# A change to a kernel

A Trainium2 kernel in raw Bass. Each change is traced through the code before it is run; then its result is given, and at the end why.

## The inputs

From the reference program:

~~~python
kernel_name = 'mk_xattn_ffn_d4_seqx_r4_6c7928'
~~~

The reference program's inputs, by name, type and shape:

~~~text
x: float32 [8, 256, 256]
ctx_1024: float32 [8, 77, 256]
fside_BxSxS2_0: float32 [8, 256, 77]
mask_BxS2_ik0: int32 [8, 77]
mask_BxS2_if0: int32 [8, 77]
L0_xattn_w_q: float32 [256, 256]
L0_xattn_b_q: float32 [256]
L0_xattn_w_k: float32 [256, 256]
L0_xattn_b_k: float32 [256]
L0_xattn_w_v: float32 [256, 256]
L0_xattn_b_v: float32 [256]
L0_xattn_w_o: float32 [256, 256]
L0_xattn_b_o: float32 [256]
L0_ffn_W_r: float32 [256, 256]
L0_ffn_W_k: float32 [256, 256]
L0_ffn_W_v: float32 [256, 256]
L0_ffn_mu_r: float32 [256]
L0_ffn_mu_k: float32 [256]
L1_ffn_w_router: float32 [8, 256]
L1_ffn_w1: float32 [8, 256, 352]
L1_ffn_w2: float32 [8, 352, 256]
L1_ffn_w3: float32 [8, 256, 352]
L2_xattn_W: float32 [256, 256]
L2_xattn_b: float32 [256]
L2_ffn_gate_w: float32 [8, 256]
L2_ffn_shared_gate: float32 [512, 256]
L2_ffn_shared_up: float32 [512, 256]
L2_ffn_shared_down: float32 [256, 512]
L2_ffn_r_gate: float32 [8, 512, 256]
L2_ffn_r_up: float32 [8, 512, 256]
L2_ffn_r_down: float32 [8, 256, 512]
L3_xattn_Wq: float32 [256, 256]
L3_xattn_Wk: float32 [256, 256]
L3_xattn_Wv: float32 [256, 256]
L3_xattn_Wo: float32 [256, 256]
L3_ffn_weight_int8: int8 [256, 256]
L3_ffn_weight_scale: float32 [256, 1]
L3_ffn_bias: float32 [256]
~~~

## The kernel

This version passes the check below. Parts that the changes do not touch are left out, as marked.

~~~python
from contextlib import ExitStack
import numpy as np
import concourse.bass as bass
import concourse.mybir as mybir
F32 = mybir.dt.float32
BF16 = mybir.dt.bfloat16
I32 = mybir.dt.int32
I8 = mybir.dt.int8
U32 = mybir.dt.uint32
ALU = mybir.AluOpType
ACT = mybir.ActivationFunctionType
AX = mybir.AxisListType
P = 128
B, S, D = 8, 256, 256
SK = 77
DH = 16
G = D // P
HG = P // DH
T = S // P
NT = B * T
UNITS = G * T
# ... lines 22 to 27 left out
KW = HG * SK
# ... lines 29 to 34 left out
def at_most(n, limit):
    return min(n, limit) if isinstance(n, int) else n
def after(engine, semaphore, count):
    if not isinstance(count, int) or count > 0:
        engine.wait_ge(semaphore, count)
def software_pipeline(engine, body, slots, depth, warm, batches=B):
# ... lines 41 to 49 left out
def build(nc, a):
    with ExitStack() as ctx:
        def sb(name, shape, dt=F32):
            return ctx.enter_context(nc.sbuf_tensor(name, shape, dt))
        def sem(name):
            return ctx.enter_context(nc.semaphore(name))
        X = sb("X", [P, NT, D])
        XT = sb("XT", [P, B, G, S + 1])
        ctxT = sb("ctxT", [P, G, B * SK])
        W = sb("W", [P, 4, G, D])
# ... lines 60 to 65 left out
        vecs = sb("vecs", [P, 6, G])
        rows = sb("rows", [P, 2, D])
# ... lines 68 to 90 left out
        VP = sb("VP", [P, G, CHUNKS, 2 * DH])
# ... lines 92 to 99 left out
        BIASf, MASKF, KTf, KBDf, SCf, PNf, PTf, QTf, OTf = carve(
            (NT * SK, B * SK, G * B * SK, G * KW, 2 * KW, 2 * PW, (CHUNKS + 1) * P, G * S, G * S))
# ... lines 102 to 104 left out
        BIAS = BIASf.rearrange("p (n k) -> p n k", n=NT)
# ... lines 106 to 111 left out
        QT = QTf.rearrange("p (g s) -> p g s", g=G)
# ... lines 113 to 115 left out
        tAf, tBf, xrf, xkf, kreluf, ksqf, rsigf, rvf = carve((G * S,) * 8)
# ... lines 117 to 119 left out
        ctxSf, gelf = carve((G * SK, S))
# ... lines 121 to 130 left out
        LTf, tri, ones, hotf, takenf, countf, wholef, tilesf, pastf, iota_f, iota_p, owner, slotff, pickedf = carve(
            (S, P, P, 2 * NT * E, NT * E, 4 * NT * E, E * NT, 4 * E, (2 * NT + E - 1) * E, 2 * NT + E - 1, NT,
             2 * NT + E - 1, 2 * NT, 2 * NT * E))
        LTs = LTf[0:E]
        hot, picked = (f.rearrange("p (k t e) -> p k t e", k=2, e=E) for f in (hotf, pickedf))
        taken = takenf.rearrange("p (t e) -> p t e", e=E)
        count = countf.rearrange("p (k t e) -> p k t e", k=4, e=E)
        whole = wholef.rearrange("p (e t) -> p e t", e=E)
        tiles_of = tilesf.rearrange("p (k e) -> p k e", e=E)
        past = pastf.rearrange("p (i e) -> p i e", e=E)
        slot_f = slotff.rearrange("p (k t) -> p k t", k=2)
        W8f, WBf, QAf, QBf, QIf, R1f = carve((G * D, G * D, G * S, G * S, G * S, G * S))
        W8 = W8f.bitcast(I8)[:, 0:G * D]
        WBF = WBf.bitcast(BF16)[:, 0:G * D].rearrange("p (g n) -> p g n", g=G)
        QI = QIf.bitcast(BF16)[:, 0:G * S].rearrange("p (g s) -> p g s", g=G)
        QA, QB, R1 = map(halves, (QAf, QBf, R1f))
        PS = ctx.enter_context(nc.psum_tensor("PS", [P, 8, 512], F32))
        BANK_PT, BANK_OT, BANK_X = 4, 6, 7
        transposed = PS[:, BANK_PT:BANK_PT + 2].rearrange("p u n -> p (u n)")
        PT_PSUM = transposed[:, 0:(CHUNKS + 1) * P]
        VL_PSUM = PS[0:HG * LEFT, BANK_X, 0:D]
        x_loaded = sem("x_loaded"); ctx_loaded = sem("ctx_loaded"); small_loaded = sem("small_loaded")
        w_loaded = sem("w_loaded"); moe_loaded = sem("moe_loaded"); mask_loaded = sem("mask_loaded")
        last_loaded = sem("last_loaded"); const_ready = sem("const_ready"); stage_done = sem("stage_done")
        kt_psum = sem("kt_psum"); v_psum = sem("v_psum"); kt_ready = sem("kt_ready"); v_ready = sem("v_ready")
        q_psum = sem("q_psum"); q_ready = sem("q_ready"); kbd_ready = sem("kbd_ready"); vp_ready = sem("vp_ready")
        vl_psum = sem("vl_psum"); vl_ready = sem("vl_ready")
        s_psum = sem("s_psum"); max_ready = sem("max_ready"); rstd_ready = sem("rstd_ready"); exp_done = sem("exp_done")
        rsum_ready = sem("rsum_ready"); p_ready = sem("p_ready"); pt_psum = sem("pt_psum"); pt_ready = sem("pt_ready")
        pv_done = sem("pv_done"); ot_ready = sem("ot_ready")
        o_psum = sem("o_psum"); stats_ready = sem("stats_ready"); xn_ready = sem("xn_ready")
        xt_psum = sem("xt_psum"); xt_ready = sem("xt_ready")
        prev_ready = sem("prev_ready"); mixed = sem("mixed"); r_psum = sem("r_psum"); k_psum = sem("k_psum")
        r_ready = sem("r_ready"); krelu_ready = sem("krelu_ready"); ksq_ready = sem("ksq_ready")
        ctxs_ready = sem("ctxs_ready"); g_psum = sem("g_psum"); g_ready = sem("g_ready")
        lt_psum = sem("lt_psum"); lt_ready = sem("lt_ready"); lg_psum = sem("lg_psum"); lg_ready = sem("lg_ready")
        route_dve = sem("route_dve"); route_act = sem("route_act")
        xs_ready = sem("xs_ready"); h_psum = sem("h_psum"); silu_ready = sem("silu_ready"); hh_ready = sem("hh_ready")
        ht_psum = sem("ht_psum"); ht_ready = sem("ht_ready"); y_psum = sem("y_psum"); y_taken = sem("y_taken"); y_ready = sem("y_ready")
        rows_ready = sem("rows_ready"); scattered = [sem(f"scattered{i}") for i in range(4)]
        slots_zeroed = sem("slots_zeroed")
        rows_in = [sem(f"rows_in{i}") for i in range(2)]; rows_out = [sem(f"rows_out{i}") for i in range(2)]
        xt2_psum = sem("xt2_psum")
        gathered = [sem(f"gathered{i}") for i in range(4)]; gathered_used = sem("gathered_used"); tri_ready = sem("tri_ready")
        taken_ready = sem("taken_ready"); count_psum = sem("count_psum")
        qi_ready = sem("qi_ready"); f_psum = sem("f_psum"); f_taken = sem("f_taken")
        part_amax = sem("part_amax"); all_amax = sem("all_amax"); w8_ready = sem("w8_ready")
        held = sem("held"); x_final = sem("x_final"); stored = sem("stored")
        block = ctx.enter_context(nc.Block())
        ST = {n: i + 1 for i, n in enumerate(
            ("setup", "a0", "f0", "m1", "r1", "e1", "n4", "a2", "r2", "s2", "e2", "n6", "a3", "q3"))}
        NORM = dict(setup=0, a0=8, f0=16, m1=24, n4=32, a2=40, n6=48, a3=56)
        SUM = dict(a0=0, f0=8, m1=16, a2=24, a3=32)
        LAYER = dict(a0=0, a2=1, a3=2)
        TOPK = dict(e1=2, e2=1)
        SLOTS = {s: NT * k + E - 1 for s, k in TOPK.items()}
        FIRST = dict(e1=0, s2=SLOTS["e1"], e2=SLOTS["e1"] + NT)
        FIRST_X = dict(e1=0, e2=SLOTS["e1"])
        WIDTH = dict(e1=F1, s2=F2, e2=F2)
# ... lines 190 to 196 left out
        def moved(stage, q, pairs=0):
# ... lines 198 to 209 left out
        def hold(engine):
            engine.nop().then_inc(held, 1)
        def xt_of(b):
            return XT[:, bass.ds(b, 1), :, 1:S + 1].rearrange("p o g s -> p (o g) s")
        def x_of(b):
            return X[:, bass.ds(b * T, T), :]
        def repeat(ap, n):
            return ap.unsqueeze(1).to_broadcast([ap.shape[0], n, ap.shape[1]])
# ... lines 218 to 232 left out
        def _(sp):
            def square(k, name):
                sp.dma_start(W[:, k], a[name].rearrange("(g p) n -> p g n", p=P)).then_inc(w_loaded, 16)
# ... lines 236 to 241 left out
            sp.dma_start(vecs[:, 0:4], a["L0_vecs"]).then_inc(small_loaded, 16)
            everywhere(rows[:, 0], "L0_bv", small_loaded)
            everywhere(rows[:, 1], "L0_bo", small_loaded)
            everywhere(MASKI, "mask0", small_loaded)
            sp.dma_start(BIAS, a["bias"].rearrange("b (t p) k -> p (b t) k", p=P)).then_inc(small_loaded, 16)
# ... lines 247 to 258 left out
            sp.wait_ge(stage_done, 4 * ST["a0"])
# ... lines 260 to 283 left out
            everywhere(rows[:, 1], "L2_b", mask_loaded)
# ... lines 285 to 290 left out
            sp.wait_ge(stage_done, 4 * ST["a2"])
# ... lines 292 to 303 left out
            sp.wait_ge(stage_done, 4 * ST["a3"])
            sp.dma_start(W8f.bitcast(I32)[:, 0:G * D // 4].rearrange("p (g n) -> p g n", g=G),
                         a["L3_w8T"].rearrange("(g p) n -> p g n", p=P)).then_inc(last_loaded, 16)
            everywhere(rows[:, 0], "L3_ws", last_loaded)
            everywhere(rows[:, 1], "L3_bias", last_loaded)
            with sp.Fori(0, B) as b:
                sp.wait_ge(x_final, b + 1)
                sp.dma_start(a["out"][bass.ds(b, 1)].rearrange("o (t p) d -> p (o t) d", p=P), x_of(b)).then_inc(stored, 16)
            sp.wait_ge(stored, 16 * B)
        @block.gpsimd
        def _(pool):
            def deviations(n, b):
                pool.drain()
                pool.wait_ge(stats_ready, n + 1)
                pool.tensor_tensor(veps[:, :], mv[:, :, 1], epsv[:, :], ALU.add)
                pool.tensor_copy(MEANS[:, bass.ds(b * T, T)], mv[:, :, 0])
                pool.drain()
                pool.tensor_tensor(RSTDS[:, bass.ds(b * T, T)], veps[:, :], halfpow[:, :], ALU.pow).then_inc(rstd_ready, 1)
            def attention(stage, keys):
                layer, norms = LAYER[stage], NORM[stage]
                u0 = B * UNITS * layer
                def block_diagonal_keys(b, g):
                    after(pool, s_psum, u0 + UNITS * b - 2 + 2 * g)
                    k = keys[:, g, bass.ds(b * SK, SK)]
# ... lines 328 to 337 stand in the diff
                        after(pool, pt_psum, u - 1)
                        s = SC[:, q].rearrange("p (h k) -> p h k", h=HG)
                        pool.tensor_tensor(PN[:, q, 0:CHUNKS * P].rearrange("p (h k) -> p h k", h=HG), s[:, :, 0:HALF],
# ... lines 341 to 348 stand in the diff
            pool.memset(ident[:, :], 0.0)
            pool.memset(headmask[:, :], 1.0)
            pool.memset(causal[:, :], 0.0)
            pool.memset(VP[:, :, :, :], 0.0)
            pool.memset(leftmask[:, :], 1.0)
            pool.memset(spreader[:, :], 0.0)
            pool.memset(XT[:, :, :, 0:1], 0.0)
            pool.memset(zeros, 0.0)
            pool.iota(iota_i[:, :], pattern=[[1, SLOTS["e1"]]], base=0, channel_multiplier=0)
            for e in range(E):
                pool.memset(iota8[:, e:e + 1], float(e))
            pool.drain()
            pool.affine_select(out=ident[:, :], in_=ident[:, :], compare_op=ALU.not_equal, fill=1.0, base=0,
                               pattern=[[-1, P]], channel_multiplier=1)
            pool.affine_select(out=headmask[:, :], in_=headmask[:, :], compare_op=ALU.is_ge, fill=0.0, base=0,
                               pattern=[[-DH, HG]], channel_multiplier=1)
            pool.affine_select(out=causal[:, :], in_=causal[:, :], compare_op=ALU.is_ge, fill=NEG, base=0,
                               pattern=[[-1, SK]], channel_multiplier=1)
            pool.affine_select(out=leftmask[:, :], in_=leftmask[:, :], compare_op=ALU.is_ge, fill=0.0, base=0,
                               pattern=[[-LEFT, HG]], channel_multiplier=1)
            pool.affine_select(out=spreader[:, :].rearrange("p (h i) -> p h i", h=HG),
                               in_=spreader[:, :].rearrange("p (h i) -> p h i", h=HG), compare_op=ALU.not_equal, fill=1.0,
                               base=-HALF, pattern=[[0, HG], [-1, LEFT]], channel_multiplier=1)
            pool.drain()
            pool.affine_select(out=headmask[:, :], in_=headmask[:, :], compare_op=ALU.is_ge, fill=0.0, base=DH - 1,
                               pattern=[[DH, HG]], channel_multiplier=-1)
# ... lines 375 to 383 left out
            attention("a0", KT)
            end_stage(pool, "a0")
            def ffn_body(b, j, live):
                if live(0):
                    after(pool, mixed, b)
                    for dst, k in ((tA, 4), (tB, 5)):
                        for g in range(G):
                            prev = XT[:, bass.ds(b, 1), g, 0:S].rearrange("p o s -> p (o s)")
                            last = pool.tensor_tensor(dst[:, g], prev, vecs[:, k, g:g + 1].to_broadcast([P, S]), ALU.mult)
# ... lines 393 to 415 left out
            def gather(stage, first, norms):
                slots = a[BUFS[stage][1]]
                K = TOPK[stage]
                for t in range(NT):
# ... lines 420 to 423 left out
                    if t % T == T - 1 and t > T:
                        deviations(norms + t // T - 1, t // T - 1)
                deviations(norms + B - 1, B - 1)
# ... lines 427 to 441 left out
            attention("a2", ctxT)
            end_stage(pool, "a2")
# ... lines 444 to 451 left out
            attention("a3", KT)
            end_stage(pool, "a3")
            pool.wait_ge(part_amax, 1)
            pool.partition_all_reduce(qsc[:, 1:2], qsc[:, 0:1], P, bass.bass_isa.ReduceOp.max).then_inc(all_amax, 1)
            end_stage(pool, "q3")
        @block.scalar
        def _(act):
            def xt_evacuate(n, b):
                act.wait_ge(xt_psum, n + 1)
                hold(act)
                act.activation(xt_of(b), PS[:, BANK_X].rearrange("p (g s) -> p g s", g=G), ACT.Copy).then_inc(xt_ready, 1)
            def plain_norm(stage):
                with act.Fori(0, B) as b:
                    xt_evacuate(NORM[stage] + b, b)
            def keys_evacuate(first, bias):
                for g in range(G):
                    act.wait_ge(kt_psum, first + g + 1)
                    dst = KT[:, g].rearrange("p (i n) -> p i n", i=2)
                    src = PS[:, 2 * g:2 * g + 2, 0:KW // 2]
                    if bias:
                        act.activation(dst, src, ACT.Identity, bias=vecs[:, 1, g:g + 1]).then_inc(kt_ready, 1)
                    else:
# ... lines 474 to 480 stand in the diff
                    hold(act)
# ... lines 482 to 487 stand in the diff
                        act.activation(OT, PS[:, BANK_OT].rearrange("p (g s) -> p g s", g=G), ACT.Copy).then_inc(ot_ready, 1)
                    if live(1):
                        u, q = u0 + UNITS * b + j - 1, (j - 1) % 2
                        act.wait_ge(max_ready, u + 1)
                        after(act, rsum_ready, u - 1)
                        for h in range(HG):
                            s = SC[:, q, h * SK:(h + 1) * SK]
                            last = act.activation(s, s, ACT.Exp, bias=mx[:, q, h:h + 1], accum_out=sm[:, q, h:h + 1])
                        last.then_inc(exp_done, 1)
                    if live(3):
                        u = u0 + UNITS * b + j - 3
                        act.wait_ge(pt_psum, u + 1)
# ... lines 500 to 527 stand in the diff
            keys_evacuate(0, True)
            plain_norm("setup")
            end_stage(act, "setup")
            attention("a0")
            def ffn_body(b, j, live):
                if live(0):
                    act.wait_ge(k_psum, b + 1)
                    act.activation(krelu, PS[:, 1].rearrange("p (g s) -> p g s", g=G), ACT.Relu).then_inc(krelu_ready, 1)
                    act.drain()
                    after(act, o_psum, SUM["f0"] + b)
                    act.activation(ksq, krelu, ACT.Square).then_inc(ksq_ready, 1)
                    act.wait_ge(r_psum, b + 1)
                    act.wait_ge(stats_ready, NORM["f0"] + b)
                    act.activation(rsig, PS[:, 0].rearrange("p (g s) -> p g s", g=G), ACT.Sigmoid).then_inc(r_ready, 1)
                    act.drain()
                if live(2):
                    xt_evacuate(NORM["f0"] + b - 2, b - 2)
            software_pipeline(act, ffn_body, 1, 2, 2)
            end_stage(act, "f0")
            def mlp_body(b, j, live):
                if live(0):
                    act.wait_ge(g_psum, b + 1)
                    act.wait_ge(o_psum, SUM["m1"] + b)
                    act.activation(gel, PS[0:SK, 0, 0:S], ACT.Gelu_apprx_tanh).then_inc(g_ready, 1)
# ... lines 552 to 555 left out
            def route(stage, first):
                with act.Fori(0, B) as b:
                    act.wait_ge(lt_psum, first + b + 1)
                    after(act, lg_psum, first + b)
                    act.activation(LTs, PS[0:E, 0, 0:S], ACT.Copy).then_inc(lt_ready, 1)
# ... lines 561 to 566 left out
            def experts(stage):
                F, u0 = WIDTH[stage], FIRST[stage]
                chunks = -(-F // P)
                def body(i, live):
                    if live(0):
                        u, q = u0 + i[0], i[1]
                        after(act, h_psum, u - 1)
                        if stage == "s2":
                            src = XT[:, bass.ds(i[2], 1), :, 1 + q * P:1 + (q + 1) * P].rearrange("p o g s -> p (o g) s")
                            hold(act)
                            act.activation(XS[:, q], src, ACT.Copy).then_inc(xs_ready, 1)
                        else:
                            act.wait_ge(xt2_psum, FIRST_X[stage] + i[0] + 1)
                            act.activation(XS[:, q], PS[:, 7, 0:D].rearrange("p (g s) -> p g s", g=G), ACT.Copy).then_inc(xs_ready, 1)
                    if live(1):
                        u, q = u0 + i[0] - 1, 1 - i[1]
# ... lines 583 to 585 left out
                    if live(2):
                        u, q = u0 + i[0] - 2, i[1]
                        act.wait_ge(ht_psum, u + 1)
                        after(act, y_psum, u - 1)
                        whole = F // P
                        last = act.activation(HT[:, q, 0:whole], PS[:, 4 + q, 0:whole * P].rearrange("p (c s) -> p c s", s=P), ACT.Copy)
                        if whole < chunks:
                            n = F - whole * P
                            last = act.activation(HT[0:n, q, whole], PS[0:n, 4 + q, whole * P:chunks * P], ACT.Copy)
                        last.then_inc(ht_ready, 1)
                tile_pipeline(act, body, NT if stage == "s2" else SLOTS[stage], 2)
                end_stage(act, stage)
            route("r1", 0)
            experts("e1")
            plain_norm("n4")
            end_stage(act, "n4")
            attention("a2")
            route("r2", B)
            experts("s2")
            experts("e2")
            keys_evacuate(G, False)
            plain_norm("n6")
            end_stage(act, "n6")
            attention("a3")
# ... lines 610 to 619 stand in the diff
                    dve.tensor_tensor(rv, result, times, ALU.mult)
                    dve.drain()
                    result = rv
                dve.tensor_tensor(x_of(b), x_of(b), result, ALU.add)
                dve.drain()
            def row_stats(n, b):
                dve.drain()
                for t in range(T):
                    dve.bn_stats(st[:, t], X[:, bass.ds(b * T + t, 1), :].rearrange("p o d -> p (o d)"))
                after(dve, rstd_ready, n)
                hold(dve)
                dve.drain()
                for t in range(T):
                    last = dve.bn_aggr(mv[:, t], st[:, t])
                last.then_inc(stats_ready, 1)
            def normalise(n, b):
                dve.wait_ge(rstd_ready, n + 1)
                after(dve, xt_psum, n)
                for t in range(T):
                    row = b * T + t
                    last = dve.tensor_scalar(XN[:, t], X[:, bass.ds(row, 1), :].rearrange("p o d -> p (o d)"),
                                             MEANS[:, bass.ds(row, 1)], RSTDS[:, bass.ds(row, 1)], ALU.subtract, ALU.mult)
                last.then_inc(xn_ready, 1)
            def plain_norm(stage):
                def body(b, j, live):
                    if live(0):
                        row_stats(NORM[stage] + b, b)
                    if live(1):
                        normalise(NORM[stage] + b - 1, b - 1)
                software_pipeline(dve, body, 1, 1, 1)
            def values_evacuate(first, bias):
                for i in range(4):
                    dve.wait_ge(v_psum, first + i + 1)
                    src = PS[0:SK, (4, 5, 6, 0)[i]].rearrange("k (b d) -> k b d", b=2)
                    if bias:
                        last = dve.tensor_tensor(V[:, 2 * i:2 * i + 2], src, repeat(rows[0:SK, 0], 2), ALU.add)
                    else:
                        last = dve.tensor_copy(V[:, 2 * i:2 * i + 2], src)
                last.then_inc(v_ready, 1)
            def attention(stage):
                layer, norms = LAYER[stage], NORM[stage]
                u0, b0 = B * UNITS * layer, B * layer
                def body(b, j, live):
                    if live(1):
                        u, q, t = u0 + UNITS * b + j - 1, (j - 1) % 2, (j - 1) % T
                        bt = b if j >= 1 else b - 1
                        dve.wait_ge(s_psum, u + 1)
                        after(dve, p_ready, u - 1)
                        s = PS[:, 2 * q:2 * q + 2, 0:KW // 2]
                        if stage == "a3":
                            z = Z[:, q].rearrange("p (i n) -> p i n", i=2)
                            dve.tensor_scalar(z, s, 0.0, NEG, ALU.is_equal, ALU.mult)
                            dve.drain()
                            dve.tensor_tensor(SC[:, q].rearrange("p (i n) -> p i n", i=2), s, z, ALU.add)
                        else:
                            bias = BIAS[:, bass.ds(T * bt + t, 1), :].unsqueeze(1).to_broadcast([P, 2, HG // 2, SK])
                            dve.tensor_tensor(SC[:, q].rearrange("p (i h k) -> p i h k", i=2, k=SK),
                                              s.rearrange("p i (h k) -> p i h k", k=SK), bias, ALU.add)
                        dve.drain()
                        dve.tensor_reduce(mx[:, q], SC[:, q].rearrange("p (h k) -> p h k", h=HG), AX.X,
                                          ALU.max, negate=True).then_inc(max_ready, 1)
                    if live(2):
                        u, q = u0 + UNITS * b + j - 2, j % 2
                        dve.wait_ge(exp_done, u + 1)
                        after(dve, p_ready, u - 1)
                        dve.reciprocal(rs[:, q], sm[:, q]).then_inc(rsum_ready, 1)
                    if j == 3 and live(0):
                        dve.wait_ge(vl_psum, b0 + b + 1)
                        after(dve, pv_done, u0 + UNITS * b)
                        dve.tensor_tensor(VL[0:HG * LEFT].rearrange("k g (h d) -> k g h d", h=HG),
# ... lines 690 to 699 stand in the diff
                            dve.tensor_reduce(amax[:, bass.ds(b - 2, 1)], XN[:, :, :], AX.XY, ALU.max,
                                              apply_absolute_value=True)
                            dve.drain()
                software_pipeline(dve, body, UNITS, 8, 2)
                end_stage(dve, stage)
            dve.wait_ge(small_loaded, 16 * 5)
            dve.tensor_scalar(MASKF, MASKI, 0, None, ALU.not_equal)
            dve.tensor_scalar(vecs[:, 4:6], vecs[:, 2:4], -1.0, 1.0, ALU.mult, ALU.add)
            dve.drain()
            pad = KBDf[:, B * SK:2 * B * SK]
            dve.tensor_scalar(pad, MASKF, -1.0, -PAD, ALU.add, ALU.mult)
            bias4 = BIASf.rearrange("p (b t k) -> p b t k", b=B, t=T)
            by_tile = lambda ap: ap.rearrange("p (b k) -> p b k", b=B).unsqueeze(2).to_broadcast([P, B, T, SK])
            dve.tensor_tensor(bias4, bias4, by_tile(MASKF), ALU.mult)
            dve.drain()
            dve.tensor_tensor(bias4, bias4, by_tile(pad), ALU.add)
            values_evacuate(0, True)
            dve.memset(PS[96:P, BANK_PT + 1, 0:P], 0.0)
            dve.wait_ge(kt_ready, G)
            dve.tensor_tensor(KT, KT, repeat(MASKF, G), ALU.mult)
            dve.tensor_scalar(vecs[:, 0], vecs[:, 0], DH ** -0.5, None, ALU.mult)
            dve.wait_ge(x_loaded, 16)
            plain_norm("setup")
            end_stage(dve, "setup")
            attention("a0")
            def ffn_body(b, j, live):
                if live(3):
                    normalise(NORM["f0"] + b - 3, b - 3)
                if live(0):
                    dve.wait_ge(prev_ready, b + 1)
                    after(dve, r_psum, b)
                    for dst, prev, k in ((xrT, tA, 2), (xkT, tB, 3)):
                        for g in range(G):
                            now = XT[:, bass.ds(b, 1), g, 1:S + 1].rearrange("p o s -> p (o s)")
                            last = dve.scalar_tensor_tensor(out=dst[:, g], in0=now, scalar=vecs[:, k, g:g + 1],
                                                            in1=prev[:, g], op0=ALU.mult, op1=ALU.add)
                    last.then_inc(mixed, 1)
                if live(2):
                    dve.wait_ge(r_ready, b - 1)
                    add_sum("f0", b - 2, bank=6, times=rsig)
# ... lines 740 to 742 left out
            def mlp_body(b, j, live):
                if live(3):
                    normalise(NORM["m1"] + b - 3, b - 3)
                if live(2):
                    add_sum("m1", b - 2, bank=6)
# ... lines 748 to 750 left out
            def running_sums(ping, pong, n, keep):
                reach = 1
                while reach < n:
                    dve.tensor_tensor(keep(pong, reach, n), keep(ping, reach, n), keep(ping, 0, n - reach), ALU.add)
# ... lines 755 to 758 left out
            def route(stage, first):
# ... lines 760 to 782 left out
                if K == 2:
                    dve.tensor_tensor(taken[:, :, :], hot[:, 0], hot[:, 1], ALU.add)
# ... lines 785 to 798 left out
                dve.tensor_tensor(slot, slot, PS[:, 2, 0:NT * E].rearrange("p (t e) -> p t e", e=E), ALU.add)
                dve.tensor_reduce(tiles_of[:, 0], whole[:, :, :], AX.X, ALU.add)
# ... lines 801 to 810 left out
                dve.tensor_reduce(owner[:, 0:n_slots], past[:, 0:n_slots], AX.X, ALU.add)
                dve.drain()
                dve.tensor_tensor(slot, slot, start.unsqueeze(1).to_broadcast([P, NT, E]), ALU.add)
# ... lines 814 to 820 left out
                for k in range(K):
                    dve.tensor_reduce(slot_f[:, k], picked[:, k], AX.X, ALU.add)
# ... lines 823 to 825 left out
                if stage == "r1":
                    dve.tensor_reduce(gsum[:, :], PR[:, :, :], AX.X, ALU.add)
# ... lines 828 to 832 left out
                    for k in range(K):
                        dve.tensor_reduce(gate[:, k], picked[:, k], AX.X, ALU.add)
# ... lines 835 to 846 left out
            def experts(stage):
                F, u0 = WIDTH[stage], FIRST[stage]
                def body(i, live):
                    if stage == "s2" and live(0):
                        rows_out_of_x(i[0], i[1], i[2] * 16 + SCATTERED)
                    if live(1):
                        u, q = u0 + i[0] - 1, 1 - i[1]
# ... lines 854 to 856 left out
                    if live(3):
                        u, q = u0 + i[0] - 3, 1 - i[1]
                        y = PS[:, 6, 0:D]
                        if stage == "s2":
# ... lines 861 to 863 left out
                            dve.tensor_tensor(x, x, y, ALU.add).then_inc(y_taken, 1)
# ... lines 865 to 871 left out
            def add_gathered(to, norm, first):
                K, before = TOPK[to], 0 if to == "e1" else SCATTERED
                dve.drain()
                def body(i, j, live):
                    if live(0):
# ... lines 877 to 881 left out
                        for k in range(K):
                            if k:
                                dve.drain()
                            if to == "e1":
                                last = dve.scalar_tensor_tensor(out=x, in0=YG[:, j, k], scalar=gate[:, k, bass.ds(t, 1)],
                                                                in1=x, op0=ALU.mult, op1=ALU.add)
                            else:
                                last = dve.tensor_tensor(x, x, YG[:, j, k], ALU.add)
# ... lines 890 to 906 left out
            dve.tensor_tensor(bias4[:, :, 0], bias4[:, :, 0], causal[:, :].unsqueeze(1).to_broadcast([P, B, SK]), ALU.add)
            add_gathered("e1", "n4", 0)
            end_stage(dve, "n4")
            attention("a2")
# ... lines 911 to 916 left out
            attention("a3")
# ... lines 918 to 925 left out
            def quant_body(b, j, live):
                if live(0):
                    dve.tensor_scalar(QA, xt_of(b), qsc[:, 3:4], 127.0, ALU.mult, ALU.min)
                    dve.drain()
                    dve.tensor_scalar(QB, QA, -128.0, ROUND, ALU.max, ALU.add)
                    dve.drain()
                    after(dve, f_psum, b)
                    dve.tensor_scalar(QI, QB, -ROUND, None, ALU.add).then_inc(qi_ready, 1)
                if live(1):
                    dve.wait_ge(f_psum, b)
                    dve.scalar_tensor_tensor(out=R1, in0=PS[:, 0].rearrange("p (t d) -> p t d", t=T),
                                             scalar=qsc[:, 2:3], in1=repeat(rows[:, 0], T),
                                             op0=ALU.mult, op1=ALU.mult).then_inc(f_taken, 1)
                    dve.drain()
                    dve.tensor_tensor(R1, R1, repeat(rows[:, 1], T), ALU.add)
                    dve.drain()
                    dve.tensor_tensor(x_of(b - 1), x_of(b - 1), R1, ALU.add).then_inc(x_final, 1)
# ... lines 943 to 946 left out
        def _(pe):
            def transpose_rows(n):
                pe.wait_ge(xn_ready, n + 1)
                for g in range(G):
                    for t in range(T):
                        last = pe.transpose(PS[:, BANK_X, g * S + t * P:g * S + (t + 1) * P],
                                            XN[:, t, g * P:(g + 1) * P], ident[:, :])
                last.then_inc(xt_psum, 1)
            def plain_norm(stage):
                n = NORM[stage]
                transpose_rows(n)
                with pe.Fori(1, B) as b:
                    pe.wait_ge(xt_ready, n + b)
                    transpose_rows(n + b)
            def keys_and_values(k0, v0):
                for g in range(G):
                    for i in range(2):
                        for c in range(G):
                            last = pe.matmul(PS[:, 2 * g + i, 0:KW // 2], W[:, 1, c, g * P:(g + 1) * P],
                                             ctxT[:, c, i * (KW // 2):(i + 1) * (KW // 2)], start=c == 0, stop=c == G - 1)
                    last.then_inc(kt_psum, 1)
                for b in range(B):
                    if b == B - 2:
                        pe.wait_ge(kt_ready, k0 + 1)
                    for c in range(G):
                        last = pe.matmul(PS[0:SK, (4, 5, 6, 0)[b // 2], (b % 2) * D:(b % 2 + 1) * D],
                                         ctxT[:, c, b * SK:(b + 1) * SK], W[:, 2, c, :], start=c == 0, stop=c == G - 1)
                    if b % 2:
                        last.then_inc(v_psum, 1)
            def two_tiles(bank, left, right):
                for t in range(T):
                    for c in range(G):
                        last = pe.matmul(PS[:, bank, t * D:(t + 1) * D], left[:, c, t * P:(t + 1) * P], right[:, c],
                                         start=c == 0, stop=c == G - 1)
                return last
            def two_chunks(bank, weights, moving):
                for g in range(G):
                    for c in range(G):
                        last = pe.matmul(PS[:, bank, g * S:(g + 1) * S], weights[:, c, g * P:(g + 1) * P], moving(c),
                                         start=c == 0, stop=c == G - 1)
                return last
            def xt_moving(b):
                return lambda c: XT[:, bass.ds(b, 1), c, 1:S + 1].rearrange("p o s -> p (o s)")
            def attention(stage):
# ... lines 991 to 1008 stand in the diff
                        pe.wait_ge(pt_ready, u + 1)
                        pe.wait_ge(vp_ready, G * (b0 + bb) + g + 1)
                        pe.wait_ge(vl_ready, b0 + bb + 1)
                        if j == 0:
                            after(pe, ot_ready, b0 + bb)
                        cols = slice(g * S + t * P, g * S + (t + 1) * P)
                        n = HG * LEFT
                        pe.matmul(PS[:, BANK_OT, cols], VL[0:n, g], PT[0:n, CHUNKS * P:], start=True, stop=False)
                        for c in range(CHUNKS):
# ... lines 1018 to 1027 stand in the diff
                        after(pe, pt_ready, u)
                        for c in range(CHUNKS + 1):
                            n = min(P, PW - c * P)
                            last = pe.transpose(PT_PSUM[0:n, c * P:(c + 1) * P], PN[:, q, c * P:c * P + n], ident[:, :])
# ... lines 1032 to 1042 stand in the diff
                        pe.matmul(VL_PSUM, spreader[0:SK, :], v, start=True, stop=True).then_inc(vl_psum, 1)
                    if j == 3 and live(11):
                        pe.wait_ge(vl_ready, at_most(b0 + b + 1, b0 + B))
                        transpose_rows(norms + b - 2)
                software_pipeline(pe, body, UNITS, 8, 2)
                end_stage(pe, stage)
            pe.wait_ge(ctx_loaded, 16)
            pe.wait_ge(w_loaded, 16 * 4)
            keys_and_values(0, 0)
            pe.wait_ge(const_ready, 1)
            plain_norm("setup")
            end_stage(pe, "setup")
            attention("a0")
            def ffn_body(b, j, live):
                if live(0):
                    pe.wait_ge(mixed, b + 1)
                    after(pe, krelu_ready, b)
                    two_chunks(1, W[:, 1], lambda c: xkT[:, c]).then_inc(k_psum, 1)
                    after(pe, r_ready, b)
                    two_tiles(0, xrT, W[:, 0]).then_inc(r_psum, 1)
                if live(1):
                    pe.wait_ge(ksq_ready, b)
                    pe.wait_ge(stats_ready, NORM["f0"] + b - 1)
                    two_tiles(6, ksq, W[:, 2]).then_inc(o_psum, 1)
                if live(2):
                    pe.wait_ge(xt_ready, NORM["f0"] + b - 2)
# ... lines 1069 to 1072 left out
            def mlp_body(b, j, live):
                if live(0):
                    pe.wait_ge(ctxs_ready, b + 1)
                    after(pe, g_ready, b)
                    for c in range(G):
                        last = pe.matmul(PS[0:SK, 0, 0:S], ctxS[:, c], xt_moving(b)(c), start=c == 0, stop=c == G - 1)
                    last.then_inc(g_psum, 1)
                if live(1):
                    pe.wait_ge(g_ready, b)
                    pe.wait_ge(stats_ready, NORM["m1"] + b - 1)
# ... lines 1083 to 1085 left out
                    last.then_inc(o_psum, 1)
                if live(2):
                    pe.wait_ge(xt_ready, NORM["m1"] + b - 2)
# ... lines 1089 to 1092 left out
            def route(stage, first):
                def body(b, j, live):
                    if live(0):
                        after(pe, lt_ready, first + b)
                        for c in range(G):
                            last = pe.matmul(PS[0:E, 0, 0:S], WR[:, c], xt_moving(b)(c), start=c == 0, stop=c == G - 1)
                        last.then_inc(lt_psum, 1)
                    if live(1):
                        pe.wait_ge(lt_ready, first + b)
                        after(pe, lg_ready, first + b - 1)
                        hold(pe)
# ... lines 1104 to 1113 left out
            def experts(stage):
                F, u0 = WIDTH[stage], FIRST[stage]
# ... lines 1116 to 1120 left out
                def body(i, live):
                    if live(0) and stage != "s2":
                        n = FIRST_X[stage] + i[0]
                        pe.wait_ge(rows_in[i[1]], moved(stage, i[1], i[2] + 1))
                        after(pe, xs_ready, u0 + i[0])
# ... lines 1126 to 1128 left out
                    if live(1):
                        u, q = u0 + i[0] - 1, 1 - i[1]
# ... lines 1131 to 1138 left out
                    if live(2):
                        u, q = u0 + i[0] - 2, i[1]
# ... lines 1141 to 1146 left out
                    if live(3):
                        u, q = u0 + i[0] - 3, 1 - i[1]
# ... lines 1149 to 1164 left out
            attention("a2")
# ... lines 1166 to 1173 left out
            attention("a3")
# ... lines 1175 to 1180 left out
def kernel(**inputs):
# ... lines 1182 to 1188 left out
    arrays = {
        "x": inputs["x"], "ctx": ctx, "ctxT": np.ascontiguousarray(ctx.reshape(-1, D).T),
        "bias": inputs["fside_BxSxS2_0"], "mask0": inputs["mask_BxS2_ik0"].reshape(-1), "mask2": inputs["mask_BxS2_if0"].reshape(-1),
# ... lines 1192 to 1206 left out
    a["out"] = nc.dram_tensor("out", (B, S, D), F32, kind="ExternalOutput").ap()
# ... lines 1208 to 1210 left out
~~~

## The check

Each version is built for the chip and then run in the instruction-level simulator with its race detector on. The run must end, and the outputs must be finite and agree with the reference within bounds. A version can fail by a data race, a semaphore race, a deadlock, NaN or inf, wrong values, a read of memory that it has not written, or a refusal by the build. The simulator fills memory that was never written with NaN and refuses most reads of bytes that still belong to an earlier tile.

## Change 1, to the kernel above

~~~diff
--- before.py
+++ after.py
@@ -328,10 +328,10 @@
                     pool.tensor_tensor(KBD[:, g].rearrange("p (h k) -> p h k", h=HG), repeat(k, HG),
                                        spread(headmask[:, :], SK), ALU.mult).then_inc(kbd_ready, 1)
                 def body(b, j, live):
-                    if j == 2 and live(10):
+                    if j == 3 and live(11):
                         deviations(norms + b - 2, b - 2)
-                    if j == 0 and live(0):
-                        block_diagonal_keys(b, 0)
+                    if j < G and live(0):
+                        block_diagonal_keys(b, j)
                     if live(2):
                         u, q = u0 + UNITS * b + j - 2, j % 2
                         pool.wait_ge(rsum_ready, u + 1)
@@ -341,8 +341,6 @@
                                            spread(rs[:, q], HALF), ALU.mult)
                         pool.tensor_tensor(PN[:, q, CHUNKS * P:PW].rearrange("p (h k) -> p h k", h=HG), s[:, :, HALF:SK],
                                            spread(rs[:, q], LEFT), ALU.mult).then_inc(p_ready, 1)
-                    if j == 1 and live(0):
-                        block_diagonal_keys(b, 1)
                 software_pipeline(pool, body, UNITS, 8, 2)
             pool.memset(epsv[:, :], EPS)
             pool.memset(halfpow[:, :], -0.5)
@@ -474,7 +472,19 @@
                         act.activation(dst, src, ACT.Copy).then_inc(kt_ready, 1)
             def attention(stage):
                 layer, norms = LAYER[stage], NORM[stage]
-                u0, b0 = B * UNITS * layer, B * layer
+                u0, q0 = B * UNITS * layer, 0 if stage == "a0" else B
+                def queries(b, g):
+                    after(act, s_psum, u0 + UNITS * b - 2 + 2 * g)
+                    hold(act)
+                    if stage == "a2":
+                        act.activation(QT[:, g], xt_of(b)[:, g], ACT.Copy, scale=DH ** -0.5).then_inc(q_ready, 1)
+                        return
+                    act.wait_ge(q_psum, G * (q0 + b) + g + 1)
+                    src = PS[:, BANK_X, g * S:(g + 1) * S]
+                    if stage == "a0":
+                        act.activation(QT[:, g], src, ACT.Identity, scale=DH ** -0.5, bias=vecs[:, 0, g:g + 1]).then_inc(q_ready, 1)
+                    else:
+                        act.activation(QT[:, g], src, ACT.Copy, scale=DH ** -0.5).then_inc(q_ready, 1)
                 def pair_values(b, g):
                     after(act, pv_done, u0 + UNITS * b - 2 + 2 * g)
                     v = V[0:HALF, bass.ds(b, 1), g * P:(g + 1) * P].rearrange("k o (m i d) -> k (o m) i d", i=2, d=DH)
@@ -482,6 +492,8 @@
                     act.activation(VP[0:HALF, g, :, 0:DH], v[:, :, 0], ACT.Copy)
                     act.activation(VP[HALF:P, g, :, DH:2 * DH], v[:, :, 1], ACT.Copy).then_inc(vp_ready, 1)
                 def body(b, j, live):
+                    if j == 0 and live(0):
+                        queries(b, 0)
                     if j == 0 and live(8):
                         act.wait_ge(pv_done, u0 + UNITS * (b - 1))
                         after(act, o_psum, SUM[stage] + b - 2)
@@ -500,28 +512,13 @@
                         after(act, pv_done, u)
                         act.activation(PT, PT_PSUM, ACT.Copy).then_inc(pt_ready, 1)
                     if j == 0 and live(0):
-                        after(act, s_psum, u0 + UNITS * b)
-                        hold(act)
-                        if stage == "a2":
-                            act.activation(QT, xt_of(b), ACT.Copy, scale=DH ** -0.5).then_inc(q_ready, 1)
-                        else:
-                            n_q = q0 + b
-                            act.wait_ge(q_psum, n_q + 1)
-                            for g in range(G):
-                                src = PS[:, BANK_X, g * S:(g + 1) * S]
-                                if stage == "a0":
-                                    last = act.activation(QT[:, g], src, ACT.Identity, scale=DH ** -0.5,
-                                                          bias=vecs[:, 0, g:g + 1])
-                                else:
-                                    last = act.activation(QT[:, g], src, ACT.Copy, scale=DH ** -0.5)
-                            last.then_inc(q_ready, 1)
+                        queries(b, 1)
                     if j == 2 and live(0):
                         pair_values(b, 0)
                     if j == 0 and live(4):
                         pair_values(b - 1, 1)
                     if j == 3 and live(11):
                         xt_evacuate(norms + b - 2, b - 2)
-                q0 = 0 if stage == "a0" else B
                 software_pipeline(act, body, UNITS, 8, 2)
                 end_stage(act, stage)
             act.wait_ge(small_loaded, 16 * 5)
@@ -610,10 +607,7 @@
             end_stage(act, "q3")
         @block.vector
         def _(dve):
-            def add_sum(stage, b, bank=BANK_X, row=None, times=None):
-                if row is not None:
-                    dve.tensor_tensor(x_of(b), x_of(b), repeat(row, T), ALU.add)
-                    dve.drain()
+            def add_sum(stage, b, bank=BANK_X, times=None):
                 dve.wait_ge(o_psum, SUM[stage] + b + 1)
                 result = PS[:, bank].rearrange("p (t d) -> p t d", t=T)
                 if times is not None:
@@ -690,10 +684,14 @@
                                           VL_PSUM.rearrange("k (g h d) -> k g h d", g=G, h=HG),
                                           spread(leftmask[0:HG * LEFT, :], DH).unsqueeze(1).to_broadcast([HG * LEFT, G, HG, DH]),
                                           ALU.mult).then_inc(vl_ready, 1)
+                    if j == 0 and live(8) and stage != "a3":
+                        dve.tensor_tensor(x_of(b - 2), x_of(b - 2), repeat(rows[:, 1], T), ALU.add)
+                        dve.drain()
                     if j == 1 and live(9):
-                        add_sum(stage, b - 2, row=None if stage == "a3" else rows[:, 1])
+                        add_sum(stage, b - 2)
+                    if j == 2 and live(10):
                         row_stats(norms + b - 2, b - 2)
-                    if j == 2 and live(10):
+                    if j == 3 and live(11):
                         normalise(norms + b - 2, b - 2)
                         if stage == "a3":
                             dve.drain()
@@ -991,18 +989,27 @@
                 layer, norms = LAYER[stage], NORM[stage]
                 u0, b0 = B * UNITS * layer, B * layer
                 wo = W[:, 0 if stage == "a2" else 3]
+                def queries(b, g):
+                    for c in range(G):
+                        last = pe.matmul(PS[:, BANK_X, g * S:(g + 1) * S], W[:, 0, c, g * P:(g + 1) * P], xt_moving(b)(c),
+                                         start=c == 0, stop=c == G - 1)
+                    last.then_inc(q_psum, 1)
                 def body(b, j, live):
                     if live(1):
                         u, q = u0 + UNITS * b + j - 1, (j - 1) % 2
                         bb, jj = (b, j - 1) if j >= 1 else (b - 1, UNITS - 1)
                         g, t = jj // T, jj % T
                         pe.wait_ge(kbd_ready, G * (b0 + bb) + g + 1)
-                        pe.wait_ge(q_ready, b0 + bb + 1)
+                        pe.wait_ge(q_ready, G * (b0 + bb) + g + 1)
                         after(pe, max_ready, u - 1)
                         for i in range(2):
                             last = pe.matmul(PS[:, 2 * q + i, 0:KW // 2], QT[:, g, t * P:(t + 1) * P],
                                              KBD[:, g, i * (KW // 2):(i + 1) * (KW // 2)], start=True, stop=True)
                         last.then_inc(s_psum, 1)
+                    if j == 0 and live(0) and stage != "a2":
+                        after(pe, q_ready, G * (b0 + b))
+                        after(pe, xt_ready, norms + b - 2)
+                        queries(b, 0)
                     if live(4):
                         u = u0 + UNITS * b + j - 4
                         bb, g, t = b - 1, j // T, j % T
@@ -1018,10 +1025,6 @@
                             last = pe.matmul(PS[2 * DH * c:2 * DH * (c + 1), BANK_OT, cols], VP[:, g, c],
                                              PT[:, c * P:(c + 1) * P], start=False, stop=True)
                         last.then_inc(pv_done, 1)
-                    if j == 0 and live(0) and stage != "a2":
-                        after(pe, q_ready, b0 + b)
-                        after(pe, xt_ready, norms + b - 2)
-                        two_chunks(BANK_X, W[:, 0], xt_moving(b)).then_inc(q_psum, 1)
                     if live(3):
                         u, q = u0 + UNITS * b + j - 3, (j - 3) % 2
                         pe.wait_ge(p_ready, u + 1)
@@ -1032,11 +1035,14 @@
                         last.then_inc(pt_psum, 1)
                     if j == 1 and live(9):
                         pe.wait_ge(ot_ready, b0 + b - 1)
-                        pe.wait_ge(q_ready, at_most(b0 + b + 1, b0 + B))
+                        pe.wait_ge(q_ready, at_most(G * (b0 + b + 1), G * (b0 + B)))
                         after(pe, xt_ready, norms + b - 2)
                         two_tiles(BANK_X, OT, wo).then_inc(o_psum, 1)
+                    if j == 0 and live(0) and stage != "a2":
+                        pe.wait_ge(q_ready, G * (b0 + b) + 1)
+                        queries(b, 1)
                     if j == 2 and live(0):
-                        pe.wait_ge(q_ready, b0 + b + 1)
+                        pe.wait_ge(q_ready, G * (b0 + b + 1))
                         after(pe, xt_ready, norms + b - 2)
                         after(pe, stats_ready, norms + b - 1)
                         v = V[:, bass.ds(b, 1), :].rearrange("k o d -> k (o d)")
~~~

### Trace

1. The diff in order.
- Pool: `deviations` moves from `j == 2` to `j == 3`; `block_diagonal_keys(b, j)` now runs before the P products for both `j` 0 and 1 (KBD, `kbd_ready`).
- ACT: `queries(b, g)` increments `q_ready` once per g. g=0 runs at the head of trip `j == 0`, g=1 near its end. It touches QT, BANK_X, `q_psum` and `s_psum`.
- DVE: `add_sum` loses `row`. The row add moves to `j == 0`, `row_stats` to `j == 2`, `normalise` to `j == 3`.
- PE: `queries` increments `q_psum` per g. g=0 now stands before the PV block (`live(4)`), g=1 after the transposes. The `q_ready` waits are scaled by G.

2. Counts. G=2, UNITS=4. ACT adds 2 to `q_ready` per batch in all three stages, so 16 per stage. PE waits `G * (b0 + bb) + g + 1`: for a0 b=0 that is 1, then 2; for a3 b=7, g=1 it is 2*23+2=48, the full total. `q_psum` rises by 2 per batch in a0 and a3 only. With `q0` = 0 or B, ACT waits 1, 2 in a0 b=0 and 17, 18 in a3 b=0, where a0 left 16. Counts agree.

3. Is QT[:, 0] overwritten while scores read it? `after(act, s_psum, u0 + UNITS * b - 2 + 2 * g)` for b=1, g=0 is 2: units 0 and 1, the g=0 users, are complete. For g=1 it is 4, all units of batch 0. PE issues unit 3 first in trip (1,0), so that wait can be met. The scores of g=0 read only `QT[:, g]`, so the split is sound.

4. Is there a cycle? PE (b,0) waits `q_ready` >= G*(b0+b)+1 before queries g=1. ACT meets it at the head of its trip (b,0), needing s_psum u0+4b-2 (PE trip (b-1,3) reaches 4b-1) and the g=0 `q_psum`, issued earlier in PE (b,0). PV at `j == 0` waits `ot_ready` b0+b-1. ACT gives that after `queries(b, 0)`, whose matmul now precedes PV. The OT copy needs `pv_done` u0+4(b-1), reached by PE (b-1,3). No cycle.

5. The norm chain, b=2. DVE (2,0) adds the row, (2,1) `add_sum`, (2,2) `row_stats(norms)`. Pool (2,3) runs `deviations`, DVE (2,3) `normalise`, PE (2,3) the transposes. PE (2,2) waits `stats_ready` norms+1, which DVE (2,2) supplies after scores PE issued at the head of (2,2). The row add is followed by `dve.drain()` before `add_sum` touches the same X rows. This chain moves forward.

6. BANK_X has several tenants: queries, the output projection, `VL_PSUM`, and `transpose_rows`. `VL_PSUM = PS[0:HG * LEFT, BANK_X, 0:D]` occupies columns 0:256, and queries g=0 writes `PS[:, BANK_X, 0:256]`: the same bytes on shared partitions. The writer of VL is PE at `j == 2`; the reader is DVE at `j == 3`, ending in `.then_inc(vl_ready, 1)`. Which wait keeps the next query matmul behind that read?

7. Before the change, PE trip (b,0) ran the PV block first, with `pe.wait_ge(vl_ready, b0 + bb + 1)` and bb=b-1. Any query matmul of batch b was therefore behind the VL read of batch b-1. Now `queries(b, 0)` precedes it, guarded by `after(pe, q_ready, G * (b0 + b))` and `after(pe, xt_ready, norms + b - 2)`, plus waits of earlier blocks.

8. Steady trips first. For b=3, PE (2,3) has `j == 3 and live(11)` true (4*2+3=11) and waits `vl_ready` b0+3, covering VL of batch 2. Queries (3,0) are ordered there, and for b=7 likewise through (6,3).

9. Now b=1 in a0. Position (0,3) is 3, so `live(11)` is false and no `vl_ready` wait occurs. PE (0,2): VL matmul, vl_psum=1. PE (0,3): score unit 2 waits `max_ready` 1; transposes of unit 0 wait `p_ready` 1. PE (1,0): score unit 3 waits `kbd_ready` 2, `q_ready` 2, `max_ready` 2. Queries (1,0) wait `q_ready` 2, met already by ACT trip (0,0), and `xt_ready` 8+1-2=7, met by setup. The matmul is then free to start.

10. Do those imply the DVE read? DVE (0,2) produces `max_ready` 2 and `rsum_ready` 1 (hence `p_ready` 1). DVE (0,3) then does max of unit 2, waits `exp_done` 2, takes the reciprocal, and only then reads VL_PSUM. Nothing PE waited for comes from after that read. `kbd_ready` 2 comes from Pool (0,1) and adds nothing. The first wait that names it is `vl_ready` 1 in PV (1,0), one block too late.

11. b=2 repeats it: (1,3) is position 7, so `live(11)` is false. PV during trips (1,j) waits only for batch 0's VL, since bb=0. Unit 7 waits `max_ready` 6, from DVE (1,2); the VL read of batch 1 is in DVE (1,3). This case is unordered too, and a3 repeats both.

12. Would real timing overlap? PE needs only unit 1's max before proceeding, while DVE still does unit 2's add, drain and reduce and awaits an exp. The query matmul may well land before or during the read. The Trainium skill's PSUM page states that a TensorE write and a VectorE read of one bank and quadrant at once raise a collision, and that the hardware does not arbitrate.

13. Remaining places. The projection at `j == 1` waits for all G `q_ready` of batch b, so ACT has emptied both halves. Queries g=1 write columns 256:512 of BANK_X while ACT may still read 0:256; does `q_ready` +1 order it? Yes, PE waits `G * (b0 + b) + 1`, incremented by ACT's g=0 evacuation. New operands (PSUM to ACT, SBUF to DVE) are of kinds those engines may use. The body of `software_pipeline` is left out; the meaning of `live(k)` is taken from its uses.

14. Weighing: counts and wait cycles close. The unordered pair is PE's `queries(1, 0)` write of BANK_X columns 0:256 against DVE's read of `VL_PSUM` for batch 0, first met in a0 and again at b=2. Wrong VL values could follow, but the detector should report the missing order first. The forecast is a data race.

Verdict before the run: it fails with a data race (chance of passing: 5 in 100).

### Result

The version failed with a data race.

~~~text
PsumBankConflict: PSUM bank conflict (core 0): DVE READ(PS) and the earlier PE WRITE(PS) both use PSUM bank 7, partitions 0-31, and nothing orders them: the earlier instruction is PE instruction #76 and engine DVE is only synchronized with PE instructions through #67.
Prior Instruction I-5053 :  PE Matmult out=[dt.float32@PS_set+3584:[[4096, 128], [1, 256]]] in=[dt.float32@XT_set+772:[[4112, 128], [1, 256]], dt.float32@W_set+256:[[2048, 128], [1, 128]]] start_tensor_calc=False stop_tensor_calc=True tile_size=(128, 128) tile_position=(0, 0)  update:S[q_psum]++1
Current Instruction I-2864 : DVE TensorTensor wait:S[vl_psum]>=1 out=[dt.float32@VL_set:[[256, 104], [1, 256]]] in=[dt.float32@PS_set+3584:[[4096, 104], [1, 256]], dt.float32@leftmask_set:[[8, 104], [0, 2], [1, 8], [0, 16]]] op=AluOpType.mult  update:S[vl_ready]++1
~~~

## Trying a fix

Steps 6 to 11 found this fault: PE #76, the `queries(1, 0)` matmul with `q_psum`, writes bank 7 unordered with DVE's `VL_PSUM` read, which knows PE only through #67. The write needs `vl_ready` for batch b-1 first; later BANK_X writes follow PV's wait.

~~~diff
--- before.py
+++ after.py
@@ -1009,4 +1009,5 @@
                     if j == 0 and live(0) and stage != "a2":
                         after(pe, q_ready, G * (b0 + b))
+                        after(pe, vl_ready, b0 + b)
                         after(pe, xt_ready, norms + b - 2)
                         queries(b, 0)
~~~

PE now waits for `vl_ready` b0+b, raised after DVE reads the previous batch's VL, in a0 and a3 alike. PV in the same trip already waits for that count. The read needs `pv_done` 4(b-1) over the layer's base, reached at PE (b-1,3), and nothing from `queries(b, 0)`, so no cycle opens. The remaining risk is a second unordered pair in the moved norm chain or in left-out lines. Chance of passing: 87 in 100.

The patched version passed the check.

The run confirms that with `after(pe, vl_ready, b0 + b)` the moved chain builds, ends without a race and agrees with the reference in the simulator; the patched version was not run on a chip. The patch cures the fault. It gives up only the start of `queries(b, 0)` before the VL read, an overlap the shared bank forbids; it still stands ahead of PV.

## Why change 1 failed

The deciding rule is the one on the Trainium skill's PSUM page: two engines in one bank and quadrant need ordering, and hardware does not arbitrate. Before the change PV's `pe.wait_ge(vl_ready, b0 + bb + 1)` stood ahead of the query matmul and protected the VL columns; the change put `queries(b, 0)` ahead of that wait. A chip could therefore raise a collision, or DVE could read query sums where VL stood, since both use columns 0:256. Which of these a chip would do was not run.

The trace in hindsight. The forecast was right, by the real cause. Steps 7 and 9 to 10 decided it, and the message confirms that exact pair.

Step 12 is false in "PE needs only unit 1's max before proceeding". The PE also needs `p_ready` 1, from unit 0's exp and reciprocal, as step 9 itself counted; both still precede the VL read. The numbers 48 and 17 in step 2, 11 in step 8, 7 in step 9 and `max_ready` 6 in step 11 recount correctly.

The repeats at b=2 and in a3 were not reported by the failing run; the patched version's wait covers them as well. Steps 8, 9 and 11 rest on the meaning of `live(k)`, which step 13 says was taken from its uses, because the body of `software_pipeline` is left out. The passing run supports step 4's claim of no cycle, and step 5's norm chain too, since the patched version keeps the `stats_ready` wait in PE (2,2).

To carry over. When a matmul is moved ahead of a block on the PE queue, list the waits it used to follow and check each tenant of its PSUM bank in every trip, including the first ones, where a later-stage wait such as the one under `live(11)` is not yet active.
